# A change to a kernel

A Trainium2 kernel in raw Bass. Each change is traced through the code before it is run; then its result is given, and at the end why.

## The inputs

From the reference program:

~~~python
kernel_name = 'mk_vit_tower_cls_d1_tok_img256_r4_bac19c'
~~~

The reference program's inputs, by name, type and shape:

~~~text
x: float32 [8, 64, 128, 64]
cls_tok: float32 [1, 1, 64]
L0_tok_W: float32 [64, 1152]
L0_attn_WQ: float32 [64, 64]
L0_attn_WK: float32 [64, 64]
L0_attn_WV: float32 [64, 64]
L0_ffn_Wr: float32 [64, 8]
L0_ffn_br: float32 [8]
L0_ffn_W1: float32 [8, 64, 64]
L0_ffn_b1: float32 [8, 64]
L0_ffn_g1: float32 [8, 64]
L0_ffn_be1: float32 [8, 64]
L0_ffn_m1: float32 [8, 64]
L0_ffn_v1: float32 [8, 64]
L0_ffn_W2: float32 [8, 64, 64]
L0_ffn_b2: float32 [8, 64]
L0_ffn_g2: float32 [8, 64]
L0_ffn_be2: float32 [8, 64]
L0_ffn_m2: float32 [8, 64]
L0_ffn_v2: float32 [8, 64]
L0_ffn_Wo: float32 [8, 64, 64]
L0_ffn_bo: float32 [8, 64]
~~~

## The kernel

This version passes the check below. Parts that the changes do not touch are left out, as marked.

~~~python
from contextlib import ExitStack
import numpy as np
import concourse.bass as bass
from concourse import mybir
F32 = mybir.dt.float32
F32R = mybir.dt.float32r
ALU = mybir.AluOpType
ACT = mybir.ActivationFunctionType
AX = mybir.AxisListType.X
NB, C, T, V = 8, 64, 128, 64
D = 64
NTOK = 16
PATCH = 16
STEP = 8
S = V * NTOK
# ... lines 16 to 20 left out
NEXP, NPAIR = 8, 4
CH = 512
# ... lines 23 to 36 left out
def tower(nc, x, cls_tok, tok_W, WQ, WK, WV, Wr, br, W1, b1, g1, be1, m1, v1,
# ... lines 38 to 45 left out
    with ctx:
# ... lines 47 to 72 left out
        ident = sb("ident", [128, 128])
# ... lines 74 to 78 left out
        qkv = sb("qkv", [64, 3, D])
        WVT = sb("WVT", [128, D])
        e0B = sb("e0B", [128, D])
        c0B = sb("c0B", [128, D])
        c1B = sb("c1B", [128, D])
# ... lines 84 to 96 left out
        bn = sb("bn", [128, 5, 2, NPAIR])
        bnr = sb("bnr", [10 * NPAIR, 128])
# ... lines 99 to 132 left out
        gx = [EPs[:, 1152:2176].rearrange("p (t n) -> p t n", t=NT), prod[:, :, :, :].rearrange("p t s d -> p t (s d)")]
        e2tok = e232[:, :, :].rearrange("p (i c) d -> p c i d", c=2)
        O32 = [xc[:, QG * i:QG * i + QG, :] for i in range(2)]
        t2 = [[PT[1][:, e, :] for e in range(NEXP)],
              [(EPs[:, CH * e:CH * e + CH] if e < 4 else t2b[:, e - 4, :]) for e in range(NEXP)]]
        yT = [UT, Z[:, 0:CH]]
        Sp = [pb(f"Sp{i}", [128, 2 * CH]) for i in range(2)]
        PTp = [pb(f"PTp{i}", [128, CH]) for i in range(2)]
        MM = pb("MM", [128, 2 * CH])
        M0, M1 = MM[:, 0:CH], MM[:, CH:2 * CH]
        L1p = [[Sp[i][:, CH * c:CH * c + CH] for c in range(2)] for i in range(2)]
        L2p = [[PTp[0][:, :], PTp[1][:, :]], L1p[0]]
        yP = [[M0, M1], L1p[1]]
        ld_first, ld_w0, ld_w, ld_ffn, ld_bn, st_cls = (
            sem(n) for n in "ld_first ld_w0 ld_w ld_ffn ld_bn st_cls".split())
        ld_x = [sem(f"ld_x{q}") for q in range(2)]
        ld_xa = [sem(f"ld_xa{q}") for q in range(2)]
        eye2_done, turn_low, turn_high, turn_pad, wodd_ready, wevn_ready, odd_done = (
            sem(n) for n in "eye2_done turn_low turn_high turn_pad wodd_ready wevn_ready odd_done".split())
        y_ready, z_done, zt_ready, h_done = (
            sem(n) for n in "y_ready z_done zt_ready h_done".split())
        n1_sum, n1_mean, n1_cent, n1_sq, n1_ss, n1_var, n1_rstd = (
            sem(n) for n in "n1_sum n1_mean n1_cent n1_sq n1_ss n1_var n1_rstd".split())
        e_done, sr_ready, sr_done, r0_done = (
            sem(n) for n in "e_done sr_ready sr_done r0_done".split())
        et_ready, et_done, g_ready, g0_done, g1_done = (
            sem(n) for n in "et_ready et_done g_ready g0_done g1_done".split())
        s_ready, max_done, negm_done, exp_done, tri_done, p_done, pt_ready, pt_done = (
            sem(n) for n in "s_ready max_done negm_done exp_done tri_done p_done pt_ready pt_done".split())
        u_ready, u_done, o_ready, p0_arg, p0_exp, p0_done, tot_done, rinv_done = (
            sem(n) for n in "u_ready u_done o_ready p0_arg p0_exp p0_done tot_done rinv_done".split())
        a0_done, ot_done, pv_done, pvs_done, h2_done = (
            sem(n) for n in "a0_done ot_done pv_done pvs_done h2_done".split())
        n2_sum, n2_mean, n2_cent, n2_sq, n2_ss, n2_var, n2_rstd = (
            sem(n) for n in "n2_sum n2_mean n2_cent n2_sq n2_ss n2_var n2_rstd".split())
        e2_done, facc_done, e2t_ready, e2t_done = (
            sem(n) for n in "e2_done facc_done e2t_ready e2t_done".split())
        passed_pool, passed_dve = (
            sem(n) for n in "passed_pool passed_dve".split())
        l1_ready, h1_done, l2_ready, t_done = (
            sem(n) for n in "l1_ready h1_done l2_ready t_done".split())
        l3_ready, y_done, tr_ready, oa_done, o_done, hw_done = (
            sem(n) for n in "l3_ready y_done tr_ready oa_done o_done hw_done".split())
        oc_done = sem("oc_done")
        st_half = [sem(f"st_half{c}") for c in range(2)]
        once = {
# ... lines 179 to 191 stand in the diff
        def nth(step, n):
            engine, = (steps for steps in once.values() if step in steps)
            return [0, *(place + 1 for place, name in enumerate(engine) if name == step)][max(n, 0)]
        def up_to_last(batches):
            return min(batches, NB) if isinstance(batches, int) else batches
        def at(value):
            return max(value, 0) if isinstance(value, int) else value
        def bc(ap, n):
            return ap.unsqueeze(2).to_broadcast([ap.shape[0], ap.shape[1], n])
        def bct(ap, n):
            return ap.unsqueeze(1).to_broadcast([ap.shape[0], n, ap.shape[1]])
        def Hb(b, t0=0, n=NT):
            return H[:, bass.ds(b, 1), t0 * D:(t0 + n) * D].rearrange("p a (t d) -> p (a t) d", d=D)
        def chunks(t):
            if t < QG:
                return [(t, 0, t + 1)]
            return [(QG + 2 * (t - QG), 0, QG), (QG + 2 * (t - QG) + 1, QG, t - QG + 1)]
        NCH = 12
        def l2_bank(b, p):
            return L2p[p % 2 if NPAIR * b + p >= NPAIR * (NB - 1) - 1 else 0]
        def place(t):
            return 2 * (t % QG) + t // QG
        block = ctx.enter_context(nc.Block())
        @block.sync
        def _(sp):
            sp.dma_start(ident[:, :], ident_in).then_inc(ld_first, 16)
            for i in range(2):
                sp.dma_start(Wraw[64 * i:64 * i + 64, :, :],
                             tok_W[:, NF * C * i:NF * C * (i + 1)].rearrange("d (f c) -> d f c", c=C)).then_inc(ld_w0, 16)
            def load_first(b):
                src = x[b, :, :, :].rearrange("c (j h r) v -> c j h (r v)", h=2, r=4)
                for js, done in ((slice(0, 9), ld_xa[b]), (slice(9, 16), ld_x[b])):
                    for half in range(2):
                        sp.dma_start(X[b][64 * half:64 * half + 64, js, :, :].rearrange("p j r v -> p j (r v)"),
                                     src[:, js, half, :]).then_inc(done, 16)
            def load_x(b, q):
                sp.wait_ge(y_ready, at(b - 1))
                for half in range(2):
                    src = x[bass.ds(b, 1), :, :, :].rearrange("a c (j h r) v -> (a c) j h (r v)", h=2, r=4)
                    sp.dma_start(X[q][64 * half:64 * half + 64, :, :, :].rearrange("p j r v -> p j (r v)"),
                                 src[:, :, half, :]).then_inc(ld_x[q], 16)
            load_first(0)
            load_first(1)
            for half in range(2):
                sp.dma_start(W1f[64 * half:64 * half + 64, :].rearrange("p (e h) -> p e h", e=NEXP),
                               W1.rearrange("e d h -> d e h")).then_inc(ld_ffn, 16)
# ... lines 238 to 263 left out
        def _(pool):
# ... lines 265 to 267 left out
            pool.wait_ge(pool_steps, nth("const_set", 3))
# ... lines 269 to 278 left out
            pool.wait_ge(pool_steps, nth("const_set", 1))
            pool.tensor_tensor(st[:, 3, 0:1], st[:, 2, 0:1], half_m[:, 0:1], ALU.pow).then_inc(pool_steps, 1)
            pool.wait_ge(act_steps, nth("bn_Tc", 1))
            pool.tensor_scalar(bn[:, 1, :, :], bn[:, 1, :, :], 1.0, EPS_BN, ALU.mult, ALU.add).then_inc(pool_steps, 1)
            pool.tensor_tensor(bn[:, 2, :, :], bn[:, 2, :, :], bn[:, 3, :, :], ALU.subtract).then_inc(pool_steps, 1)
            pool.wait_ge(pool_steps, nth("bn_var", 1))
            pool.tensor_tensor(bn[:, 1, :, :], bn[:, 1, :, :], half_m[:, 0:2 * NPAIR].rearrange("p (l a) -> p l a", l=2),
                               ALU.pow).then_inc(pool_steps, 1)
            pool.wait_ge(pool_steps, nth("bn_rstd", 1))
            pool.tensor_tensor(bn_s[:, :, :], bn[:, 1, :, :], bn[:, 0, :, :], ALU.mult).then_inc(pool_steps, 1)
            pool.wait_ge(pool_steps, nth("bn_scale", 1))
            pool.tensor_tensor(bn[:, 2, :, :], bn[:, 2, :, :], bn_s[:, :, :], ALU.mult).then_inc(pool_steps, 1)
            pool.wait_ge(pool_steps, nth("bn_ms", 1))
            pool.tensor_tensor(bn_c[:, :, :], bn[:, 2, :, :], bn[:, 4, :, :], ALU.add).then_inc(pool_steps, 1)
            pool.wait_ge(pool_steps, nth("bn_shift", 1))
            pool.memset(c2sel[:, :], 0.0).then_inc(pool_steps, 1)
            pool.wait_ge(pool_steps, nth("bn_c2z", 1))
            pool.tensor_tensor(dgs.rearrange("p (a n) -> p a n", a=NPAIR), bct(ident[:, :], NPAIR), bc(bn_s[:, 1, :], 128),
                               ALU.mult).then_inc(pool_steps, 1)
            def ln1_rstd(b):
                pool.wait_ge(n1_ss, at(b + 1))
                pool.sem_inc(passed_pool)
                pool.tensor_scalar(st[:, 2, :], st[:, 1, :], 1.0 / D, EPS_LN, ALU.mult, ALU.add).then_inc(n1_var, 1)
                pool.wait_ge(n1_var, at(b + 1))
                pool.sem_inc(passed_pool)
                pool.tensor_tensor(st[:, 3, :], st[:, 2, :], cst[:, 8:8 + NT], ALU.pow).then_inc(n1_rstd, 1)
            def tri(b, t):
                pool.wait_ge(exp_done, at(8 * b + t + 1))
                pool.sem_inc(passed_pool)
                blk_ = EP[:, t % 2, 128 * t:128 * t + 128]
                pool.affine_select(out=blk_, in_=blk_, compare_op=ALU.is_ge, fill=0.0, base=0,
                                   pattern=[[-1, 128]], channel_multiplier=1).then_inc(tri_done, 1)
            def add_rest(b, g):
                pool.wait_ge(a0_done, at(2 * b + g + 1))
                pool.sem_inc(passed_pool)
                pool.tensor_tensor(pv[:, :, :], bc(pz[:, 4, :], D), bct(v0B[:, :], QG), ALU.mult).then_inc(pv_done, 1)
                pool.wait_ge(pv_done, at(2 * b + g + 1))
                pool.sem_inc(passed_pool)
                hb = Hb(b, QG * g, QG)
                pool.tensor_tensor(hb, hb, pv[:, :, :], ALU.add).then_inc(pvs_done, 1)
                pool.wait_ge(ot_done, at(2 * b + g + 1))
                pool.sem_inc(passed_pool)
                pool.wait_ge(pvs_done, at(2 * b + g + 1))
                pool.sem_inc(passed_pool)
                pool.tensor_tensor(hb, hb, ot[:, :, :], ALU.add).then_inc(h2_done, 1)
            def ln2_rstd(b):
                pool.wait_ge(n2_ss, at(b + 1))
                pool.sem_inc(passed_pool)
                pool.tensor_scalar(st2[:, 2, :], st2[:, 1, :], 1.0 / D, EPS_LN, ALU.mult, ALU.add).then_inc(n2_var, 1)
                pool.wait_ge(n2_var, at(b + 1))
                pool.sem_inc(passed_pool)
                pool.tensor_tensor(st2[:, 3, :], st2[:, 2, :], cst[:, 8:8 + NT], ALU.pow).then_inc(n2_rstd, 1)
            def feat_sum(b):
                pool.wait_ge(e2t_done, at(b + 1))
                pool.sem_inc(passed_pool)
# ... lines 334 to 346 stand in the diff
                        tri(b, t + 1)
                    elif not last:
                        tri(b + 1, 0)
                    if not first:
                        if t == 2:
                            add_rest(b - 1, 1)
                        if t == 5:
                            ln2_rstd(b - 1)
                        if t == 7:
                            feat_sum(b - 1)
                    if not last:
                        if t == 1:
                            ln1_rstd(b + 1)
                    if t == 6:
                        add_rest(b, 0)
                    if t == 5 and last:
                        class_h()
            def class_h():
                pool.wait_ge(dve_steps, nth("k_a0", 1))
                pool.tensor_tensor(ccx[:, :], v0B[0:8, :], clsS[:, 6:7].to_broadcast([8, D]), ALU.mult).then_inc(pool_steps, 1)
                pool.wait_ge(pool_steps, nth("k_h1", 1))
                pool.tensor_tensor(h2c[:, :], ccx[:, :], c0B[0:8, :], ALU.add).then_inc(pool_steps, 1)
            def class_rstd():
                pool.wait_ge(dve_steps, nth("k_ss", 1))
                pool.tensor_scalar(clsS[:, 10:11], clsS[:, 9:10], 1.0 / D, EPS_LN, ALU.mult, ALU.add).then_inc(pool_steps, 1)
                pool.wait_ge(pool_steps, nth("k_var", 1))
                pool.tensor_tensor(clsS[:, 11:12], clsS[:, 10:11], cst[0:8, 8:9], ALU.pow).then_inc(pool_steps, 1)
            body(0, 0, first=True)
            with pool.Fori(0, NB // 2 - 1) as j:
                body(2 * j + 1, 1)
                body(2 * j + 2, 0)
            body(NB - 1, 1, last=True)
            class_rstd()
            add_rest(NB - 1, 1)
            ln2_rstd(NB - 1)
            def resid(b, c):
                hb = Hb(b, QG * c, QG)
                pool.tensor_tensor(hb, hb, wob[:, QG * c:QG * c + QG, :], ALU.add).then_inc(hw_done, 1)
            pool.wait_ge(dve_steps, nth("c_m", 2))
            pool.wait_ge(dve_steps, nth("q_w", 1))
            pool.tensor_tensor(t2c[:, :, :], t2c[:, :, :], bc(gw9[0:64, NT, :], 8), ALU.mult).then_inc(pool_steps, 1)
            pool.wait_ge(dve_steps, nth("q_wbc", 1))
            pool.tensor_tensor(h2c[:, :], h2c[:, :], wob[0:8, NT, :], ALU.add).then_inc(hw_done, 1)
            with pool.Fori(0, NB) as b:
                resid(b, 0)
                resid(b, 1)
        @block.scalar
        def _(act):
            def copy(dst, src):
                return act.activation(dst, src, ACT.Copy)
            act.dma_start(dft[:, :], dft_in).then_inc(ld_first, 16)
            for n, src in enumerate((WQ, WK, WV)):
                act.dma_start(qkv[:, n, :], src).then_inc(ld_w, 16)
            act.dma_start(c0B[:, :], cls_tok[0, :, :].to_broadcast([128, D])).then_inc(ld_w, 16)
            for n, src in enumerate((g1, g2, v1, v2, b1, b2, m1, m2, be1, be2)):
                act.dma_start(bnr[NPAIR * n:NPAIR * n + NPAIR, :], src.rearrange("(a s) k -> a (s k)", s=2)).then_inc(ld_bn, 16)
# ... lines 403 to 416 stand in the diff
                copy(Zv, M0[:, :].rearrange("p (n v) -> p v n", n=NTOK)).then_inc(z_done, 1)
            def h_copy(b):
                act.wait_ge(zt_ready, at(b + 1))
                copy(Hb(b).rearrange("p (c i) d -> p c i d", c=2), M0[:, :].rearrange("p (i c d) -> p c i d", c=2, d=D))\
                    .then_inc(h_done, 1)
            def ln1_sq(b, q):
                act.wait_ge(n1_cent, at(b + 1))
                act.activation(sq[:, :, :], xc[:, :, :], ACT.Square).then_inc(n1_sq, 1)
            def et_copy(b, q):
                act.wait_ge(et_ready, at(b + 1))
                copy(eT[q][:, :], M1[:, :]).then_inc(et_done, 1)
            def sr_copy(b, q):
                act.wait_ge(sr_ready, at(b + 1))
                act.wait_ge(a0_done, at(2 * (b - 1)))
                copy(sr[q][:, :, :], PTp[1][:, 384:384 + 2 * NT].rearrange("p (t s) -> p t s", s=2)).then_inc(sr_done, 1)
            def g_copy(b, q):
                act.wait_ge(g_ready, at(b + 1))
                copy(G[q][:, CH:S], PTp[0][:, :]).then_inc(g1_done, 1)
                copy(G[q][:, 0:CH], M1[:, :]).then_inc(g0_done, 1)
            def expo(b, q, t):
                act.wait_ge(negm_done, at(8 * b + t + 1))
                act.wait_ge(p_done, at(8 * b + t - 1))
                n = 128 * (t + 1)
                act.activation(EP[:, t % 2, 0:n], Sp[t % 2][:, 0:n], ACT.Exp, bias=negm[q][:, t:t + 1],
                               scale=SCALE).then_inc(exp_done, 1)
            def pt_copy(b, t):
                for i, k0, n in chunks(t):
                    act.wait_ge(pt_ready, at(NCH * b + i + 1))
                    g, tq = t // QG, t % QG
                    if tq == 0:
                        act.wait_ge(u_ready, at(2 * (b - 1) + g + 1))
                    copy(PT[g][:, k0:k0 + n, 128 * tq:128 * tq + 128],
                         PTp[i % 2][:, 0:128 * n].rearrange("p (k q) -> p k q", q=128)).then_inc(pt_done, 1)
            def u_copy(b, g):
                act.wait_ge(u_ready, at(2 * b + g + 1))
                act.wait_ge(o_ready, at(2 * b + g))
                copy(UT[:, :], M1[:, :]).then_inc(u_done, 1)
            def class_exp(b, g):
                act.wait_ge(p0_arg, at(2 * b + g + 1))
                act.activation(pz[:, 1, :], pz[:, 0, :], ACT.Exp).then_inc(p0_exp, 1)
            def ln2_sq(b):
                act.wait_ge(n2_cent, at(b + 1))
                act.wait_ge(e2t_ready, at(b))
                act.activation(e232[:, :, :], xc2[:, :, :], ACT.Square).then_inc(n2_sq, 1)
            def e2t_copy(b):
# ... lines 462 to 467 stand in the diff
            act.wait_ge(pe_steps, nth("c_vec", 1))
            copy(ag[:, :, :], M1[:, 0:2 * D].rearrange("p (a d) -> p a d", a=2)).then_inc(act_steps, 1)
            copy(v0B[:, :], M1[:, 2 * D:3 * D]).then_inc(act_steps, 1)
            act.wait_ge(pool_steps, nth("ag_z", 1))
            for c in range(2):
                copy(agT[64 * c:64 * c + 64, 2 * c:2 * c + 2], M1[64 * c:64 * c + 64, 384:386]).then_inc(act_steps, 1)
            ln1_sq(0, 0)
            act.wait_ge(pe_steps, nth("bn_rows", 1))
            copy(s2B, PTp[0][:, 0:NPAIR * D]).then_inc(act_steps, 1)
            act.wait_ge(pool_steps, nth("bn_c2z", 1))
            for s, c2 in enumerate((PTp[0][:, 256:260], PTp[1][:, 256:260])):
                act.activation(negc2[:, s:NEXP:2], c2, ACT.Copy, scale=-1.0).then_inc(act_steps, 1)
            for s, c2 in enumerate((PTp[0][0:64, 256:260], PTp[1][0:64, 256:260])):
                copy(c2sel[:, (NEXP + 1) * s::2 * (NEXP + 1)], c2).then_inc(act_steps, 1)
            et_copy(0, 0)
            g_copy(0, 0)
            sr_copy(0, 0)
            z_copy(1)
            expo(0, 0, 0)
            h_copy(1)
            def body(b, q, first=False, last=False, y_next=True):
                for t in range(NT):
                    if t > 0:
                        pt_copy(b, t - 1)
                    elif not first:
                        pt_copy(b - 1, NT - 1)
                    if t == 5 and not last:
                        sr_copy(b + 1, 1 - q)
                    if t == 3 and not last:
                        et_copy(b + 1, 1 - q)
                    if t == 4 and not last:
                        g_copy(b + 1, 1 - q)
                    if t == 7 and y_next:
                        z_copy(b + 2)
                    if t < NT - 1:
                        expo(b, q, t + 1)
                    elif not last:
                        expo(b + 1, 1 - q, 0)
                    if t == 7 and y_next:
                        h_copy(b + 2)
                    if t == 0 and not last:
                        ln1_sq(b + 1, 1 - q)
                    if not first:
                        if t == 1:
                            class_exp(b - 1, 1)
# ... lines 513 to 515 left out
                        if t == 7 and last:
                            act.wait_ge(dve_steps, nth("k_cent", 1))
                            act.activation(e2c[:, :], ccx[:, :], ACT.Square).then_inc(act_steps, 1)
# ... lines 519 to 549 left out
            copy(e2cT[:, :], M0[0:64, 128:136]).then_inc(act_steps, 1)
            copy(f64[:, :], M0[0:64, 144:272]).then_inc(act_steps, 1)
            h1_pair(1, 0)
            act.wait_ge(pe_steps, nth("c_l1", 1))
# ... lines 554 to 560 left out
            for i in range(NPAIR):
                act.wait_ge(pe_steps, nth("q_bc", i + 1))
                copy(WB[:, 2 * i:2 * i + 2, :], (MM, Sp[0], Sp[1], MM)[i][:, :].rearrange("p (e s) -> p e s", e=2))\
                    .then_inc(act_steps, 1)
            act.wait_ge(pe_steps, nth("q_wT", 1))
            copy(wT[:, 0:S], Sp[0][0:8, :]).then_inc(act_steps, 1)
            copy(wT[:, S:S + 128], Sp[1][0:8, 0:128]).then_inc(act_steps, 1)
            def y_copy(b, c):
                act.wait_ge(l3_ready, at(4 * b + 4))
                act.wait_ge(tr_ready, at(2 * b + c - 1))
                copy(yT[c][:, :], yP[b // (NB - 1)][c]).then_inc(y_done, 1)
# ... lines 572 to 574 left out
            act.wait_ge(pe_steps, nth("c_l3", 1))
            copy(yTc[:, :], M1[0:64, 128:136]).then_inc(act_steps, 1)
# ... lines 577 to 585 left out
        def _(dve):
            dve.wait_ge(ld_first, 32)
            dve.tensor_tensor(eye2[:, :], ident[:, 0:D], ident[:, D:2 * D], ALU.add).then_inc(eye2_done, 1)
# ... lines 589 to 592 left out
            dve.wait_ge(ld_w, 64)
# ... lines 594 to 597 left out
            dve.tensor_scalar(c1B[:, :], c0B[:, :], st[:, 0, 0:1], None, ALU.add).then_inc(dve_steps, 1)
# ... lines 599 to 604 left out
            dve.wait_ge(act_steps, nth("c_sq", 1))
            dve.reduce_sum(st[:, 1, 0:1], e0B[:, :], AX).then_inc(dve_steps, 1)
            dve.wait_ge(pool_steps, nth("c_rstd", 1))
            dve.tensor_scalar(e0B[:, :], c1B[:, :], st[:, 3, 0:1], None, ALU.mult).then_inc(dve_steps, 1)
# ... lines 609 to 660 left out
            def o_norm(b, g):
                dve.wait_ge(o_ready, at(2 * b + g + 1))
                dve.wait_ge(h2_done, at(2 * b + g))
                dve.tensor_tensor(ot[:, :, :], M1[:, 0:QG * D].rearrange("p (t d) -> p t d", d=D), bc(pz[:, 3, :], D),
# ... lines 665 to 684 left out
            dve.wait_ge(act_steps, nth("c_vecc", 2))
            dve.wait_ge(dve_steps, nth("c_e0", 1))
            dve.tensor_tensor(c1B[:, :], e0B[:, :], ag[:, 1, :], ALU.mult).then_inc(dve_steps, 1)
            dve.wait_ge(dve_steps, nth("c_w00p", 1))
            dve.reduce_sum(w00[:, :], c1B[:, :], AX).then_inc(dve_steps, 1)
            ln1_sr(0, 0)
            smax(0, 0, 0)
            def class_max():
                dve.wait_ge(pe_steps, nth("k_r0T", 1))
# ... lines 694 to 775 left out
            dve.wait_ge(pe_steps, nth("k_eT", 1))
            dve.tensor_tensor(bo_s[:, :], M0[0:NEXP, 288:288 + D], bo_s[:, :], ALU.add).then_inc(dve_steps, 1)
            ln2_ss(b)
            dve.wait_ge(pe_steps, nth("q_lf", 1))
# ... lines 780 to 782 left out
            dve.wait_ge(pe_steps, nth("c_l2", 1))
            for s in range(2):
                dve.tensor_tensor(t2c[:, s:NEXP:2, :], ((M0, M1)[s][0:64, 384:416]).rearrange("p (a n) -> p a n", n=8),
                                  bc(negc2[0:64, s:NEXP:2], 8), ALU.max).then_inc(dve_steps, 1)
            dve.wait_ge(pe_steps, nth("q_lg", 1))
# ... lines 788 to 823 left out
            dve.wait_ge(pe_steps, nth("q_bc", 1))
# ... lines 825 to 827 left out
            dve.wait_ge(pe_steps, nth("q_bc", 2))
            spread(3)
            dve.wait_ge(act_steps, nth("q_bcc", 2))
            gated(0, 1)
            dve.wait_ge(act_steps, nth("q_bcc", 3))
            gated(0, 2)
            dve.wait_ge(pe_steps, nth("q_wb", 1))
            dve.tensor_copy(wob[:, 0:NT, :], M0[:, :].rearrange("p (t d) -> p t d", d=D))
            dve.tensor_copy(wob[:, NT, :], M1[:, 0:D]).then_inc(dve_steps, 1)
            dve.wait_ge(act_steps, nth("q_bcc", 4))
            gated(0, 3)
            dve.wait_ge(pe_steps, nth("c_tr", 1))
            dve.wait_ge(hw_done, 1)
            dve.tensor_tensor(Oc[:, :], M1[0:8, 192:192 + D], h2c[:, :], ALU.add).then_inc(oc_done, 1)
            for b in range(1, NB):
                gated(b, 0)
                gated(b, 1)
                gated(b, 2)
                if b == NB - 1:
                    gated(b, 3)
                out_add(b - 1, 0)
                out_add(b - 1, 1)
                if b < NB - 1:
                    gated(b, 3)
            out_add(NB - 1, 0)
            out_add(NB - 1, 1)
        @block.tensor
        def _(pe):
            ON = dict(start=True, stop=True)
            def fold(c0, freqs):
                for f in freqs:
                    if f == 7:
                        pe.wait_ge(turn_high, 1)
                    for half in range(2):
                        a = (4 * half * f) % PATCH
                        ang = turn[:, a:a + 3 * f + 1:f, :] if f else bct(turn[:, 0, :], 4)
                        pe.matmul(Sp[0][64 * half:64 * half + 64, c0:c0 + 4 * D], Wraw[:, f, :], ang,
                                  start=(f == freqs[0]), stop=(f == freqs[-1]), skip_group_check=True)
            def fold_pad(c0, freqs):
                for f in freqs:
                    ins = pe.matmul(Sp[0][64:128, c0 + 4 * D:c0 + 5 * D], Wraw[:, f, :], turn[:, NANG + PADF.index(f), :],
                                    start=(f == freqs[0]), stop=(f == freqs[-1]), skip_group_check=True)
                return ins
            pe.wait_ge(ld_w0, 32)
            pe.wait_ge(turn_low, 1)
            fold(0, (1, 3, 5, 7))
            pe.wait_ge(turn_pad, 1)
# ... lines 875 to 888 stand in the diff
                    pe.wait_ge(h_done, at(b))
                if n == 0 and j0 == 8:
                    pe.wait_ge(ld_x[b], 32)
                for c in range(2):
                    vs = slice(32 * c, 32 * c + 32)
                    rows = slice(64 * c, 64 * c + 64)
                    if n < 4:
                        pe.matmul(M0[rows, 32 * j0:32 * j0 + 256], Wef[:, n, 0, :], X[b][:, j0:j0 + 8, n, vs],
                                  start=(n == 0), stop=False, skip_group_check=True)
                    else:
                        j1 = min(j0 + 9, 16)
                        pe.matmul(M0[rows, 32 * j0:32 * (j1 - 1)], Wef[:, n - 4, 1, :], X[b][:, j0 + 1:j1, n - 4, vs],
                                  start=False, stop=(n == 7 and j0 == 0), skip_group_check=True)
                if n == 7 and j0 == 8:
                    y_pad(b).then_inc(y_ready, 1)
            def y_pad(q):
                for c in range(2):
                    ins = pe.matmul(M0[64 * c:64 * c + 64, CH - 32:CH], Wef[64:128, 4, 1, :], X[q][64:128, 15, 3, 32 * c:32 * c + 32],
                                    start=False, stop=True, skip_group_check=True)
                return ins
            def y_piece(b, q, n):
                if n == 0:
                    pe.wait_ge(ld_x[q], at(16 * b + 32 - 16 * q))
                    pe.wait_ge(h_done, at(b))
                for c in range(2):
                    vs = slice(32 * c, 32 * c + 32)
                    if n < 4:
                        pe.matmul(M0[64 * c:64 * c + 64, :], Wef[:, n, 0, :], X[q][:, :, n, vs],
                                  start=(n == 0), stop=False, skip_group_check=True)
                    else:
                        pe.matmul(M0[64 * c:64 * c + 64, 0:CH - 32], Wef[:, n - 4, 1, :], X[q][:, 1:16, n - 4, vs],
                                  start=False, stop=False, skip_group_check=True)
                if n == 7:
                    y_pad(q).then_inc(y_ready, 1)
            def z_turn(b):
                pe.wait_ge(z_done, at(b + 1))
                for i in range(QG):
                    ins = pe.transpose(M0[:, 128 * i:128 * i + 128], Z[:, 128 * i:128 * i + 128], ident[:, :])
                ins.then_inc(zt_ready, 1)
            def e_turn(b, q):
                pe.wait_ge(e_done, at(b + 1))
                pe.wait_ge(ot_done, at(2 * (b - 1)))
                for i in range(QG):
                    ins = pe.transpose(M1[:, 128 * i:128 * i + 128], e32[q][:, 2 * i:2 * i + 2, :], ident[:, :])
                ins.then_inc(et_ready, 1)
            def g_pair(b, q):
                pe.wait_ge(et_done, at(b + 1))
                pe.wait_ge(pt_done, at(NCH * (b - 1) + 3))
                for c in range(2):
                    rows = slice(64 * c, 64 * c + 64)
                    ins = pe.matmul((M1, PTp[0])[c][:, :], A32[rows, :, :], eT[q][rows, :], **ON)
                ins.then_inc(g_ready, 1)
            def sr_turn(b, q):
                pe.wait_ge(pt_done, at(NCH * (b - 1) + 4))
                for i in range(QG):
                    ins = pe.matmul(PTp[1][:, 384 + 4 * i:388 + 4 * i], eT[q][:, 128 * i:128 * i + 128], agT[:, :], **ON)
                ins.then_inc(sr_ready, 1)
            def score(b, q, t):
# ... lines 947 to 949 left out
                    pe.wait_ge(g1_done, at(b + 1))
                pe.wait_ge(p_done, at(8 * b + t - 1))
                for c in range(2):
                    rows = slice(64 * c, 64 * c + 64)
                    ins = pe.matmul(Sp[t % 2][:, CH * c:CH * c + CH], G[q][rows, 128 * t:128 * t + 128], eT[q][rows, :], **ON)
                ins.then_inc(s_ready, 1)
            def p_turn(b, t):
                for i, k0, n in chunks(t):
                    pe.wait_ge(p_done, at(8 * b + t + 1))
                    pe.wait_ge(pt_done, at(NCH * b + i - 1))
                    if i == 1:
                        pe.wait_ge(sr_done, 1)
                    if i == 7:
                        pe.wait_ge(sr_done, up_to_last(b + 2))
                    if i == QG:
                        pe.wait_ge(g1_done, up_to_last(b + 2))
                    for k in range(n):
                        ins = pe.transpose(PTp[i % 2][:, 128 * k:128 * k + 128],
                                           EP[:, 2, 128 * (k0 + k):128 * (k0 + k) + 128], ident[:, :])
                    ins.then_inc(pt_ready, 1)
            def u_group(b, q, g):
                pe.wait_ge(pt_done, at(NCH * b + (NCH if g else QG)))
                pe.wait_ge(ot_done, at(2 * b + g))
                if g == 0:
                    pe.wait_ge(g0_done, up_to_last(b + 2))
                else:
                    pe.wait_ge(e2t_done, at(b))
                nk = QG * (g + 1)
                for k in range(nk):
                    q0 = 128 * max(0, k - QG * g)
                    half = slice(D * (k % 2), D * (k % 2) + D)
                    ins = pe.matmul(M1[half, q0:CH], e32[q][:, place(k), :], PT[g][:, k, q0:CH],
                                    start=(k < 2), stop=(k >= nk - 2), skip_group_check=True)
                ins.then_inc(u_ready, 1)
            def o_group(b, g):
                pe.wait_ge(u_done, at(2 * b + g + 1))
                for i in range(QG):
                    rows = slice(0, D if g == 0 and i == 0 else 128)
                    ins = pe.matmul(M1[:, D * i:D * i + D], UT[rows, 128 * i:128 * i + 128], WVT[rows, :], **ON)
                ins.then_inc(o_ready, 1)
            def e2_turn(b):
                pe.wait_ge(e2_done, at(b + 1))
                for i in range(QG):
                    ins = pe.transpose(M1[:, 128 * i:128 * i + 128], e232[:, 2 * i:2 * i + 2, :], ident[:, :])
                ins.then_inc(e2t_ready, 1)
# ... lines 995 to 1002 stand in the diff
            z_turn(0)
            pe.wait_ge(act_steps, nth("c_e0Tc", 1))
            pe.matmul(M1[:, 0:D], e0T[:, :], AT32[:, :], **ON)
            pe.matmul(M1[:, D:2 * D], e0T[:, :], A32[0:64, 0, :], **ON)
            for c in range(2):
# ... lines 1008 to 1013 stand in the diff
                          dgs.rearrange("p (a n) -> p a n", a=NPAIR)[:, :, 64 * s:64 * s + 64], **ON)
            for c in range(2):
                for s in range(2):
# ... lines 1017 to 1030 stand in the diff
            z_turn(1)
            def body(b, q, first=False, last=False, y_next=True):
                for t in range(NT):
                    if t < NT - 2:
                        score(b, q, t + 2)
                    if not last:
                        if t == 3:
                            e_turn(b + 1, 1 - q)
                        if t == 4:
                            sr_turn(b + 1, 1 - q)
                        if t >= NT - 2:
                            score(b + 1, 1 - q, t - (NT - 2))
                    p_turn(b, t)
                    if not first:
                        if t == 0:
                            u_group(b - 1, 1 - q, 1)
                        if t == 1:
                            o_group(b - 1, 1)
                    if t == 5:
                        o_group(b, 0)
                    if y_next:
                        for n in ((), (0, 1), (2, 3), (4,), (5,), (6,), (7,), ())[t]:
                            y_piece(b + 2, q, n)
                        if t == 7:
                            z_turn(b + 2)
                    if t == 3 and not last:
                        g_pair(b + 1, 1 - q)
                    if t == 4:
                        u_group(b, q, 0)
                    if t == 7 and not first:
                        pe.wait_ge(ot_done, at(2 * b + 1))
                        e2_turn(b - 1)
                    if t == 1 and last:
                        pe.wait_ge(r0_done, at(NB))
                        pe.wait_ge(h_done, at(NB))
                        pe.transpose(M0[0:8, 0:128], r0max[:, :], ident[:, :]).then_inc(pe_steps, 1)
            body(0, 0, first=True)
            with pe.Fori(0, NB // 2 - 2) as j:
                body(2 * j + 1, 1)
                body(2 * j + 2, 0)
            body(NB - 3, 1)
            body(NB - 2, 0, y_next=False)
            body(NB - 1, 1, last=True, y_next=False)
            b = NB - 1
            pe.wait_ge(ld_ffn, 16 * 10)
            pe.wait_ge(pool_steps, nth("bn_w2", 1))
            def layer1(b, p):
# ... lines 1078 to 1083 left out
                for s in range(2):
                    for c in range(2):
                        rows = slice(64 * c, 64 * c + 64)
                        ins = pe.matmul(L1p[p % 2][c][64 * s:64 * s + 64, :], W1f[rows, 128 * p + 64 * s:128 * p + 64 * s + 64],
                                        E2T[rows, b, :], **ON)
                        if s == 1:
                            ins.then_inc(l1_ready, 1)
            def layer2(b, p):
# ... lines 1092 to 1097 left out
                for c in range(2):
                    for s in range(2):
                        rows = slice(64 * s, 64 * s + 64)
                        ins = pe.matmul(l2_bank(b, p)[s][64 * c:64 * c + 64, :], W2f[rows, p, :], h1[b % 2][rows, c, p, :], **ON)
# ... lines 1102 to 1118 left out
            def turn_out(b, c):
                pe.wait_ge(y_done, at(2 * b + c + 1))
                for i in range(QG):
                    ins = pe.transpose(yP[b // (NB - 1)][c][:, 128 * i:128 * i + 128], yT[c][:, 128 * i:128 * i + 128], ident[:, :])
                ins.then_inc(tr_ready, 1)
            def weight_rows(i):
# ... lines 1125 to 1131 left out
                for t in range(NT):
                    ins = pe.transpose((MM, Sp[0], Sp[1], MM)[i][:, 128 * t:128 * t + 128], gx[i % 2][:, t, :], ident[:, :])
                ins.then_inc(pe_steps, 1)
# ... lines 1135 to 1142 left out
            pe.wait_ge(act_steps, nth("bn_c2", 2))
# ... lines 1144 to 1146 left out
            pe.transpose(M0[0:64, 128:136], e2c[:, :], ident[0:8, 0:8])
            pe.matmul(M0[0:64, 144:272], e2c[:, :], onesf[0:8, 0:128], **ON).then_inc(pe_steps, 1)
# ... lines 1149 to 1152 left out
            for p in range(NPAIR):
                ins = pe.matmul(M0[:, 352 + 8 * p:360 + 8 * p], W1f[0:64, 128 * p:128 * p + 128], e2cT[:, :], **ON)
            ins.then_inc(pe_steps, 1)
            layer1(1, 1)
            pe.wait_ge(act_steps, nth("c_h1", NPAIR))
            for i in range(QG):
                pe.matmul(M0[:, 16 * i:16 * i + 16], facc[:, 0, 128 * i:128 * i + 128], WrB[:, :], **ON)
            pe.matmul(M0[:, 64:72], f64[:, :], WrB[0:64, 0:NEXP], **ON).then_inc(pe_steps, 1)
            pe.wait_ge(ot_done, at(2 * NB))
            pe.wait_ge(dve_steps, nth("q_lga", 1))
            for p in range(NPAIR):
                for s in range(2):
                    rows = slice(64 * s, 64 * s + 64)
                    ins = pe.matmul((M0, M1)[s][0:64, 384 + 8 * p:392 + 8 * p], W2f[rows, p, :], h1c[rows, p, :], **ON)
            ins.then_inc(pe_steps, 1)
# ... lines 1168 to 1170 left out
            for i in range(QG):
                ins = pe.matmul(M0[:, 16 * i:16 * i + 16], E2T[:, b, 128 * i:128 * i + 128], WrB[:, :], **ON)
            ins.then_inc(pe_steps, 1)
# ... lines 1174 to 1181 left out
            for t in range(NT):
                pe.transpose(Sp[0][0:8, 128 * t:128 * t + 128], gw9[:, place(t), :], ident[:, :])
            pe.transpose(Sp[1][0:8, 0:128], gw9[:, NT, :], ident[:, :]).then_inc(pe_steps, 1)
# ... lines 1185 to 1187 left out
            for t in range(NT + 1):
                ins = pe.matmul(MM[:, D * t:D * t + D], wT[:, 128 * t:128 * t + 128], bo_s[:, :], **ON)
            ins.then_inc(pe_steps, 1)
# ... lines 1191 to 1196 left out
            for e in range(NEXP):
                ins = pe.matmul(M1[0:64, 128:136], Wof[0:64, e, :], t2c[:, e, :], start=(e == 0), stop=(e == NEXP - 1),
                                skip_group_check=True)
            ins.then_inc(pe_steps, 1)
            layer1(2, 1)
            pe.wait_ge(act_steps, nth("c_y", 1))
            pe.transpose(M1[0:8, 192:192 + D], yTc[:, :], ident[0:64, 0:64]).then_inc(pe_steps, 1)
# ... lines 1204 to 1249 left out
~~~

## The check

Each version is built for the chip and then run in the instruction-level simulator with its race detector on. The run must end, and the outputs must be finite and agree with the reference within bounds. A version can fail by a data race, a semaphore race, a deadlock, NaN or inf, wrong values, a read of memory that it has not written, or a refusal by the build. The simulator fills memory that was never written with NaN and refuses most reads of bytes that still belong to an earlier tile. The race detector takes semaphore waits and drains, with what follows from them, as order. Queue order serves between TensorE's matmuls and transposes, except in the row-tile case below; on another engine it does not order a compute instruction's write after an earlier compute instruction's read, whatever the distance. It also counts as data races, when nothing orders them, two engines on one PSUM bank and 32-partition quadrant, reads included; two matmuls from different row tiles of one tiling mode into one bank and quadrant; and two Pool instructions in which different Q7 cores both read or both write the same 16 partitions, the cores being counted from each operand's start partition. A wait on an engine's compute instruction covers its earlier compute instructions. Most reads of SBUF or PSUM bytes last written under another tensor's name are refused, padding included.

## Change 1, to the kernel above

~~~diff
--- before.py
+++ after.py
@@ -179,13 +179,13 @@
             "pool_steps": """const_set const_set const_set const_set ag_z wr_z c_var c_rstd bn_var bn_m bn_rstd bn_scale bn_ms bn_shift
                 bn_c2z bn_diag bn_w2
                 k_h1 k_h2 k_var k_rstd c_t""".split(),
-            "act_steps": """a_copied a_copied a_copied a_copied bn_Tc c_sq c_e0Tc c_vecc c_vecc c_ag c_ag
+            "act_steps": """c_sq a_copied a_copied a_copied a_copied bn_Tc c_e0Tc c_vecc c_vecc c_ag c_ag
                 bn_row bn_neg bn_neg bn_c2 bn_c2
                 k_exp k_sq k_eTc q_cmc c_h1 c_h1 c_h1 c_h1 q_exp q_bcc q_bcc q_bcc q_bcc q_wTc q_wTc c_y""".split(),
             "dve_steps": """c_sum c_mean c_cent wef_done wef_done wef_done c_ss c_e0 c_w00p c_w00
                 k_max k_max2 k_neg k_p0 k_tot k_rc k_a0 k_sum k_mean k_cent k_ss k_e2
                 bn_bo q_lga c_m c_m q_lgb q_mx q_sub q_sum q_rc q_w q_gx q_gx q_gx q_gx q_wbc""".split(),
-            "pe_steps": """bn_T a_ready c_e0T c_vec bn_rows k_r0T k_eT c_l1 q_lf c_l2 q_lg
+            "pe_steps": """a_ready bn_T c_e0T c_vec bn_rows k_r0T k_eT c_l1 q_lf c_l2 q_lg
                 q_bc q_bc q_bc q_bc q_wT q_wb c_l3 c_tr""".split(),
         }
         pool_steps, act_steps, dve_steps, pe_steps = (sem(engine) for engine in once)
@@ -334,13 +334,13 @@
                 pool.wait_ge(facc_done, at(b + 1))
                 pool.sem_inc(passed_pool)
                 pool.tensor_tensor(facc[:, :, :], facc[:, :, :], E2T[:, bass.ds(b, 1), :], ALU.add).then_inc(facc_done, 1)
+            pool.wait_ge(pool_steps, nth("const_set", 4))
+            ln1_rstd(0)
+            tri(0, 0)
             pool.wait_ge(ld_ffn, 16 * 10)
             pool.wait_ge(act_steps, nth("bn_row", 1))
             pool.tensor_tensor(W2f[:, :, :], W2f[:, :, :], s2B.rearrange("p (a n) -> p a n", a=NPAIR),
                                ALU.mult).then_inc(pool_steps, 1)
-            pool.wait_ge(pool_steps, nth("const_set", 4))
-            ln1_rstd(0)
-            tri(0, 0)
             def body(b, q, first=False, last=False):
                 for t in range(NT):
                     if t < NT - 1:
@@ -403,14 +403,13 @@
             act.wait_ge(wodd_ready, 1)
             copy(sumO[:, 0:4, :], Sp[0][:, 0:4 * D].rearrange("p (r d) -> p r d", d=D)).then_inc(odd_done, 1)
             copy(sumO[64:128, 4, :], Sp[0][64:128, 4 * D:5 * D]).then_inc(odd_done, 1)
+            act.wait_ge(dve_steps, nth("c_cent", 1))
+            act.activation(e0B[:, :], c1B[:, :], ACT.Square).then_inc(act_steps, 1)
             act.wait_ge(pe_steps, nth("a_ready", 1))
             for i in range(2):
                 copy(A32[:, i, :], M1[:, 0:D]).then_inc(act_steps, 1)
             copy(AT32[:, :], M1[0:64, D:2 * D]).then_inc(act_steps, 1)
             copy(WVT[:, :], M1[:, 2 * D:3 * D]).then_inc(act_steps, 1)
-            copy(bn[:, :, :, :], M1[:, 320:360].rearrange("p (n l a) -> p n l a", n=5, l=2)).then_inc(act_steps, 1)
-            act.wait_ge(dve_steps, nth("c_cent", 1))
-            act.activation(e0B[:, :], c1B[:, :], ACT.Square).then_inc(act_steps, 1)
             def z_copy(b):
                 act.wait_ge(y_ready, at(b + 1))
                 act.wait_ge(zt_ready, at(b))
@@ -462,6 +461,8 @@
                 act.wait_ge(e2t_ready, at(b + 1))
                 copy(E2T[:, bass.ds(b, 1), :], M1[:, :].unsqueeze(1)).then_inc(e2t_done, 1)
             z_copy(0)
+            act.wait_ge(pe_steps, nth("bn_T", 1))
+            copy(bn[:, :, :, :], M1[:, 320:360].rearrange("p (n l a) -> p n l a", n=5, l=2)).then_inc(act_steps, 1)
             act.wait_ge(pe_steps, nth("c_e0T", 1))
             copy(e0T[:, :], M1[0:64, 3 * D:3 * D + 128]).then_inc(act_steps, 1)
             h_copy(0)
@@ -875,14 +876,6 @@
             fold_pad(0, (1, 3, 5, 7)).then_inc(wodd_ready, 1)
             fold(CH, (0, 2, 4, 6, 8))
             fold_pad(CH, (0,)).then_inc(wevn_ready, 1)
-            pe.wait_ge(ld_w, 64)
-            pe.wait_ge(ld_bn, 160)
-            pe.transpose(M1[:, 320:360], bnr[:, :], ident[0:40, 0:40]).then_inc(pe_steps, 1)
-            pe.matmul(M1[0:64, D:2 * D], qkv[:, 1, :], qkv[:, 0, :], **ON)
-            for row in (0, 64):
-                pe.matmul(M1[row:row + 64, 0:D], qkv[:, 0, :], qkv[:, 1, :], **ON)
-                ins = pe.matmul(M1[row:row + 64, 2 * D:3 * D], qkv[:, 2, :], ident[0:64, 0:64], **ON)
-            ins.then_inc(pe_steps, 1)
             def y_part(b, n, j0):
                 if n == 0 and j0 == 0:
                     pe.wait_ge(ld_xa[b], 32)
@@ -995,8 +988,16 @@
             pe.wait_ge(dve_steps, nth("wef_done", 3))
             for n in range(8):
                 y_part(0, n, 0)
+            pe.wait_ge(ld_w, 64)
+            pe.matmul(M1[0:64, D:2 * D], qkv[:, 1, :], qkv[:, 0, :], **ON)
+            for row in (0, 64):
+                pe.matmul(M1[row:row + 64, 0:D], qkv[:, 0, :], qkv[:, 1, :], **ON)
+                ins = pe.matmul(M1[row:row + 64, 2 * D:3 * D], qkv[:, 2, :], ident[0:64, 0:64], **ON)
+            ins.then_inc(pe_steps, 1)
             for n in range(8):
                 y_part(0, n, 8)
+            pe.wait_ge(ld_bn, 160)
+            pe.transpose(M1[:, 320:360], bnr[:, :], ident[0:40, 0:40]).then_inc(pe_steps, 1)
             pe.wait_ge(dve_steps, nth("c_e0", 1))
             pe.wait_ge(act_steps, nth("bn_Tc", 1))
             pe.transpose(M1[0:64, 3 * D:3 * D + 128], e0B[:, :], ident[:, :]).then_inc(pe_steps, 1)
@@ -1008,6 +1009,8 @@
                 pe.matmul(M1[64 * c:64 * c + 64, 384:385], AT32[:, :], e0T[:, 0:1], **ON)
             pe.matmul(M1[:, 385:386], A32[0:64, :, :], e0T[:, 0:1], **ON)
             pe.matmul(M1[:, 2 * D:3 * D], e0T[:, :], WVT[0:64, :], **ON).then_inc(pe_steps, 1)
+            for n in range(8):
+                y_part(1, n, 0)
             pe.wait_ge(pool_steps, nth("bn_diag", 1))
             for s in range(2):
                 pe.matmul(PTp[0][64 * s:64 * s + 64, 0:NPAIR * D], onesf[:, 0:64],
@@ -1017,14 +1020,13 @@
                     rows = slice(64 * s, 64 * s + 64)
                     ins = pe.matmul(PTp[s][64 * c:64 * c + 64, 256:260], ident[rows, rows], bn_c[rows, 1, :], **ON)
             ins.then_inc(pe_steps, 1)
-            for n in range(8):
-                y_part(1, n, 0)
-            for n in range(8):
-                y_part(1, n, 8)
             pe.wait_ge(act_steps, nth("c_vecc", 2))
             pe.wait_ge(act_steps, nth("c_ag", 2))
             e_turn(0, 0)
+            pe.wait_ge(act_steps, nth("bn_c2", 2))
             g_pair(0, 0)
+            for n in range(8):
+                y_part(1, n, 8)
             sr_turn(0, 0)
             score(0, 0, 0)
             score(0, 0, 1)
~~~

### Trace

1. Hunks in order.
- `once`: `c_sq` moves to the front of `act_steps`, and `a_ready` and `bn_T` swap in `pe_steps`.
- Pool: `const_set` 4, `ln1_rstd(0)` and `tri(0, 0)` move ahead of the `W2f` scaling.
- Act: the Square into `e0B` moves ahead of the `a_ready` wait, and the `bn` copy leaves this place.
- Act: the `bn` copy from `M1[:, 320:360]` lands after `z_copy(0)`, behind a new wait on `bn_T`.
- PE: the qkv matmuls and the `bnr` transpose leave the start, with their waits on `ld_w` and `ld_bn`.
- PE: the qkv matmuls into M1 go between `y_part(0, n, 0)` and `y_part(0, n, 8)`; the transpose follows behind `ld_bn` 160.
- PE: `y_part(1, n, 0)` moves ahead of the `bn_diag` wait.
- PE: a new wait on `bn_c2` 2 precedes `g_pair(0, 0)`, and `y_part(1, n, 8)` follows it.

2. Semaphore values. Act: `c_sq` = 1, `a_copied` = 2 to 5, `bn_Tc` = 6, `c_e0Tc` = 7. The new act order is Square, two `A32` copies, `AT32`, `WVT`, `bn` copy, `e0T` copy, which matches. PE: `a_ready` = 1 on the last qkv matmul, `bn_T` = 2 on the transpose, `c_e0T` = 3, again in code order.

3. Bank layout. `MM` is `[128, 2 * CH]` with CH = 512, so M1 = columns 512 to 1023, which is one bank of 512 fp32. The Trainium skill, PSUM — Partial Sum Buffer, states that two engines on one bank and quadrant collide even at disjoint columns. Columns 0:192 (qkv results) and 320:360 (bn rows) lie in the same bank.

4. Act reads of M1. After `act.wait_ge(pe_steps, nth("a_ready", 1))`, act reads `M1[:, 0:D]` twice, then `M1[0:64, D:2 * D]`, then `M1[:, 2 * D:3 * D]`, over all four quadrants. In the old code the `bnr` transpose came before the matmul carrying `a_ready`, so that wait covered it.

5. Is the moved `pe.transpose(M1[:, 320:360], bnr[:, :], ...)` ordered after those reads? It writes 128 partitions of M1. The PE waits between `a_ready` and the transpose are these.
- `y_part(0, 0, 8)` waits `ld_x[0]` 32, a DMA issued by sync with no wait on act.
- `h_done` at(0) belongs to j0 == 0 and has value 0.
- `ld_bn` 160 counts DMAs that act issues at its start, before the `wodd_ready` wait and before the `A32` copies, so it says nothing about those copies.

6. Does an earlier PE wait cover the copies? `wef_done` 3 precedes `a_ready`, and the copies follow `a_ready`, so it cannot. The wait on `bn_Tc` comes after the transpose. The lines from `a_ready` to the transpose are all printed. In the other direction, act waits for `bn_T` only after `z_copy(0)`, which is after the four copies. Neither side is ordered: a PE write and act reads share bank M1 on all quadrants.

7. A cycle before that point? The Square waits `c_cent` = 3 on `dve_steps`, ahead of `wef_done` (4 to 6). The printed line before `c1B` needs `ld_w` 64 only. Lines 594 to 604 are left out. `z_copy(0)` waits `y_ready` 1 from `y_pad(0)`, which PE reaches with DMA waits alone. `c_e0` needs `c_sq` and `c_rstd`; on Pool `c_rstd` comes before the `bn_Tc` wait. No cycle is printed here.

8. The `e0B` transpose into `M1[0:64, 192:320]` waits `bn_Tc` = 6. That wait covers act's earlier copies, so this write is ordered.

9. `y_part(1, 0, 0)` writes M0 behind `h_done` 1, and `h_copy(0)` follows the `e0T` copy on act, which needs only `c_e0T`. The read of M0 is complete before the write.

10. `g_pair(0, 0)` writes `PTp[0]`, which act reads in `bn_row`, `bn_neg` and `bn_c2`; the new wait on `bn_c2` 2 closes that. `bn_c2z` and `bn_diag` come from Pool before `ln1_rstd(0)`, and act reaches `bn_c2` before `et_copy(0, 0)`. `sr_turn` on `PTp[1]` lies behind the same wait.

11. Accumulation split. `y_part(1, n, 0)` uses M0 columns 0:256 and finishes; `y_part(1, 0, 8)` restarts with `start=True` on columns 256:512. The matmuls in between write `PTp` and M1, other banks, so the bits of M0 are undisturbed.

12. Pool reorder. `tri(0, 0)` waits `exp_done` 1, and `expo(0, 0, 0)` follows `z_copy(1)`, which needs `y_ready` 2 from PE before `score(0, 0, 0)`. `bn_w2` is awaited by PE only after the bodies, so the delay forms no cycle.

13. Weighing. Steps 5 and 6 find a PE write into bank M1 with no semaphore between it and four act reads of that bank. The absence of order holds on every schedule and is met in the prologue of batch 0. The other places closed on printed lines. The check should report a PSUM bank conflict as a data race.

Verdict before the run: it fails with a data race (chance of passing: 4 in 100).

### Result

The version failed with a data race.

~~~text
PsumBankConflict: PSUM bank conflict (core 0): PE WRITE(MM) and the earlier Activation READ(MM) both use PSUM bank 7, partitions 0-31, and nothing orders them: the earlier instruction is Activation instruction #22 and engine PE is only synchronized with Activation instructions through #17.
Prior Instruction I-586 : ACT Activation out=[dt.float32@WVT_set:[[64, 128], [1, 64]]] in=[dt.float32@MM_set+640:[[1024, 128], [1, 64]], 0, 1, 0] func=ActivationFunctionType.Copy  update:S[act_steps]++1
Current Instruction I-2545 :  PE Matmult wait:S[ld_bn]>=160 out=[dt.float32@MM_set+832:[[1024, 128], [1, 40]]] in=[dt.float32@ident_set:[[128, 40], [1, 40]], dt.float32@bnr_set:[[128, 40], [1, 128]]] start_tensor_calc=True stop_tensor_calc=True is_transpose=True tile_size=(64, 128) tile_position=(0, 0)  update:S[pe_steps]++1
~~~

## Trying a fix

Steps 5 and 6 found this. `MM_set+640` is `M1[:, 128:192]`, read by the `WVT` copy, Activation #22; `MM_set+832` is the `bnr` transpose at M1 column 320, with PE synchronized only through #17. The repair tried is to make PE wait for the fourth `a_copied`, directly before that transpose.

~~~diff
--- before.py
+++ after.py
@@ -998,4 +998,5 @@
                 y_part(0, n, 8)
             pe.wait_ge(ld_bn, 160)
+            pe.wait_ge(act_steps, nth("a_copied", 4))
             pe.transpose(M1[:, 320:360], bnr[:, :], ident[0:40, 0:40]).then_inc(pe_steps, 1)
             pe.wait_ge(dve_steps, nth("c_e0", 1))
~~~

The new wait is `act_steps` at least 5, the `WVT` copy, and it covers the three copies before it. Act reaches that copy behind `wodd_ready`, `c_cent` and `a_ready`; PE has given its two signals by then, and its wait on `wef_done` 3 already covers `c_cent`, so no cycle is added. The main risk is a hidden fault: the later `W2f` scaling reads `s2B`, whose storage is on left-out lines and may be reused. Chance of passing: 84 in 100.

The patched version passed the check.

The run confirms that one wait clears the fault with the rest of the change kept, and that neither a cycle nor a second conflict shows in the simulator; the patched version was not run on a chip. The patch cures the fault. It gives up only overlap of the `bnr` transpose with the four copies. The `s2B` risk, which rested on left-out lines, did not show. No hunk was tested alone.

## Why change 1 failed

The deciding rule comes from the Trainium skill, PSUM — Partial Sum Buffer: two engines must not use one bank and quadrant at once, even on disjoint columns. In the original kernel the transpose preceded the matmul that raises `a_ready`, so TensorE queue order and the `a_ready` wait protected the copies.

On a chip the eight `y_part(0, n, 8)` calls may hide the overlap (not run), but an overlap raises `PSUM_COLLISION`, status 1004, and the reads can return wrong data.

The trace in hindsight. Steps 5 and 6 decided it: they listed the TensorE waits between `a_ready` and the transpose and found none on the copies. Step 3 supplied the bank rule. Step 7 has two false details, and neither touches the verdict. Line 598, the write of `c1B`, is printed, so only lines 594 to 597 and 599 to 604 are left out. TensorE reaches `y_pad(0)` with DMA waits alone only after its wait on `wef_done` 3; before that it also waits on `turn_low`, `turn_high` and `turn_pad`. Step 7 left the VectorE and Pool order partly to left-out lines. The patched version differs from the failing one by one wait, so in the simulator its pass settles that doubt and agrees with steps 8 to 12: no cycle and no second conflict.

To carry over. When a TensorE write into PSUM is moved behind the increment that releases another engine's reads of the same bank and quadrant, check that the write is ordered after the last of those reads, by a wait on it or through other waits. Disjoint columns do not order them, nor does a wait on a DMA that was issued before those reads.
